# A change to a kernel

A Trainium2 kernel in raw Bass. Each change is traced through the code before it is run; then its result is given, and at the end why.

## The inputs

From the reference program:

~~~python
kernel_name = 'mk_conv_attn_hybrid_d2_conv_nchw384_r2_262ab9'
~~~

The reference program's inputs, by name, type and shape:

~~~text
x: float32 [32, 192, 32, 32]
L0_conv_w_qkv: float32 [576, 192]
L0_conv_b_qkv: float32 [576]
L0_conv_temperature: float32 [8, 1, 1]
L0_conv_w_proj: float32 [192, 192]
L0_conv_b_proj: float32 [192]
L1_attn_Wq: float32 [192, 192]
L1_attn_Wk: float32 [192, 192]
L1_attn_Wv: float32 [192, 192]
L1_ffn_W1: float32 [768, 192]
L1_ffn_b1: float32 [768]
L1_ffn_W2: float32 [192, 768]
L1_ffn_b2: float32 [192]
~~~

## The kernel

This version passes the check below. Parts that the changes do not touch are left out, as marked.

~~~python
from contextlib import ExitStack
import numpy as np
import concourse.bass as bass
from concourse import mybir
F32 = mybir.dt.float32
F16 = mybir.dt.float16
BF16 = mybir.dt.bfloat16
ALU = mybir.AluOpType
ACT = mybir.ActivationFunctionType
AX = mybir.AxisListType
RMAX = bass.bass_isa.ReduceOp.max
RADD = bass.bass_isa.ReduceOp.add
P = 128
C = 192
CH = C // 2
NTOK = 1024
TT = NTOK // P
# ... lines 18 to 21 left out
HID = 4 * C
MH = HID // P
# ... lines 24 to 75 left out
LN_PER = 26
# ... lines 77 to 92 left out
def hybrid_kernel(nc, x, wa, wb, wv, wpt, bp, temp, w3, w1, b1, w2, b2, out):
    B = x.shape[0]
    GS = B // NGROUPS
    assert GS % 2 == 0 and B - NGROUPS * GS == 2
    ctx = ExitStack()
    with ctx:
        def sb(name, shape, dt=F32):
            return ctx.enter_context(nc.sbuf_tensor(name, shape, dt))
        def sem(name):
            return ctx.enter_context(nc.semaphore(name))
# ... lines 103 to 107 left out
        epst = sb("epst", [P, TT])
        halfneg = sb("halfneg", [P, TT])
        WT = sb("WT", [CH + 1, 2, 2 * C])
        WV = sb("WV", [CH, 2, C + 1])
        WPT = sb("WPT", [CH, 2, C])
        IADD = sb("IADD", [CH + 1, 2, C])
        blockmask = sb("blockmask", [CH, 2, CH])
        tempc = sb("tempc", [CH, 2])
        W3h = sb("W3h", [P, 3, 3 * C], F16)
        W3l = sb("W3l", [P, 3, 3 * C], F16)
        W1b = sb("W1b", [P, 3, HID], F16)
# ... lines 119 to 124 stand in the diff
        Z = XT[:, :, 0:C]
        zt = sb("zt", [P, 3, NTOK], F16)
        small = zt[:, :, :].rearrange("p a b -> p (a b)").bitcast(F32)
        G = small[0:CH + 1, 0:2 * (C + 1)].rearrange("p (a b) -> p a b", a=2)
        TK = small[0:CH + 1, 386:386 + 2 * C].rearrange("p (a b) -> p a b", a=2)
        U = small[0:CH, 770:770 + 2 * C].rearrange("p (a b) -> p a b", a=2)
        LOG = small[0:CH, 1154:1154 + 2 * CH].rearrange("p (a b) -> p a b", a=2)
        NK = sb("NK", [CH, 4])
        RD = sb("RD", [CH, 2, CH])
        ATT = RD
        MT = sb("MT", [CH + 1, 2, C])
        hi_z = sb("hi_z", [P, 3 * NTOK], F16)
        QKH = hi_z[:, :].rearrange("p (a b) -> p a b", a=3)
        zcat = hi_z[:, :].rearrange("p (a b) -> p a b", a=TT)
        PROD = hi_z[0:CH + 1, :].bitcast(F32)[:, 0:4 * C].rearrange("p (a b) -> p a b", a=2)
        T0 = sb("T0", [P, 2, TT, C])
        QS0 = sb("QS0", [P, NH, NTOK], F16)
        KS0 = sb("KS0", [P, NH, NTOK], F16)
        V0 = sb("V0", [P, TT, C])
        odd = sb("odd", [P, GS * 3 * NTOK if GS * 3 * NTOK > 18432 else 18432], F16)
        QS1 = odd[:, 0:6144].rearrange("p (a b) -> p a b", a=NH)
        KS1 = odd[:, 6144:12288].rearrange("p (a b) -> p a b", a=NH)
        QKL = odd[:, 12288:15360].rearrange("p (a b) -> p a b", a=3)
        V1 = odd[:, 15360:18432].bitcast(F32).rearrange("p (a b) -> p a b", a=TT)
        QS, KS, V = [QS0, QS1], [KS0, KS1], [V0, V1]
        Z2 = odd[:, 0:GS * 3 * NTOK].rearrange("p (b h j n) -> p b h j n", b=GS, h=2, j=3)
        Y2 = odd[:, 0:GS * 3 * NTOK].bitcast(F32).rearrange("p (b h n) -> p b h n", b=GS, h=2)
        T1 = sb("T1", [P, GS, TT, C])
        T1H = T1[:, :, :, :].rearrange("p b (h t) c -> p b h (t c)", h=2)
        work = sb("work", [P, 9216])
        PS = [work[:, 0:1024].rearrange("p (a b) -> p a b", a=2), work[:, 1024:3072].rearrange("p (a b) -> p a b", a=2)]
        PTS = [work[:, 3072:5120].rearrange("p (a b) -> p a b", a=RING),
# ... lines 157 to 163 stand in the diff
        rowsum = sb("rowsum", [P, 3 * BATCH * SUMS])
        nmax = sb("nmax", [P, MAXES])
        stats = sb("stats", [P, TT, 6])
        mv = sb("mv", [P, TT, 2])
        rstd = sb("rstd", [P, TT])
        rsums = sb("rsums", [P, 3 * BATCH])
        gm1 = sb("gm1", [P, GS, MH])
# ... lines 171 to 175 left out
        W2f = scratch[:, 6336:7488].rearrange("p (a b) -> p a b", a=MH)
        W2c = scratch[:, 7488:8640].rearrange("p (a b) -> p a b", a=MH)
# ... lines 178 to 188 left out
        S = ctx.enter_context(nc.psum_tensor("S", [P, 2, 1024], F32))
        PT = [ctx.enter_context(nc.psum_tensor(f"PT{i}", [P, 512], F32)) for i in range(2)]
        OUT = ctx.enter_context(nc.psum_tensor("OUT", [P, 512], F32))
        FR = ctx.enter_context(nc.psum_tensor("FR", [P, 512], F32))
        FB = [FR[:, :], S[:, 0, 512:1024]]
        Y = [S[:, i // 2, 512 * (i % 2):512 * (i % 2) + 512] for i in range(4)]
        ZP = [FR[:, :], OUT[:, :]]
        w_in = sem("w_in")
        bias_in = sem("bias_in")
        cst_made = sem("cst_made")
# ... lines 199 to 221 left out
        t1_step = sem("t1_step")
        ln2_step = sem("ln2_step")
        rstd2_made = sem("rstd2_made")
        z2lo_made = sem("z2lo_made")
# ... lines 226 to 232 stand in the diff
        y_full = sem("y_full")
        gelu_made = sem("gelu_made")
        hhi_made = sem("hhi_made")
        hhi_copied = sem("hhi_copied")
# ... lines 237 to 247 left out
        def groups(e, body, tail):
            with e.Fori(0, NGROUPS) as g:
                with e.Fori(0, GS // 2) as p:
                    body(e.snap(g * (GS // 2) + p), p)
# ... lines 252 to 275 left out
        def alone(e):
            e.sem_inc(passed, 1)
        block = ctx.enter_context(nc.Block())
        @block.sync
        def _(sp):
            for dst, src in ((WT[0:CH + 1, 0, :], wa), (WT[0:CH, 1, :], wb), (WV[:, :, :], wv), (WPT[:, :, :], wpt),
# ... lines 282 to 288 stand in the diff
            def front(pair, u, more):
                if more:
                    sp.wait_ge(front_full, after(pair, u, FRONT_STEPS, STEPS.index("t3") + 1))
                    load_x(pair * 2 + (u + 1))
                sp.wait_ge(qklo_made, after(pair, u, 6, 6))
                for grp in range(2):
                    for r, stack, srcs in ((grp, QS, (QKH, QKL, QKH, QKL)), (2 + grp, KS, (QKH, QKH, QKL, QKL))):
                        for part in range(4):
                            sp.dma_start(stack[u % 2][32 * part:32 * part + 32, 3 * grp:3 * grp + 3, :],
                                         srcs[part][32 * r:32 * r + 32, :, :]).then_inc(stacked[grp], 16)
            def store(b, s, n):
                hf = s % 2
                sp.wait_ge(os_made, n)
                sp.dma_start(out[b].rearrange("(c p) n -> p c n", p=CH)[:, :, 512 * hf:512 * hf + 512],
                             OS[:, s, :, :]).then_inc(stored[s], 16)
            for s in range(4):
                sp.sem_inc(stored[s], 16)
            load_x(0)
            front(0, 0, True)
            def pair_body(pair, p):
                for u in range(2):
                    front(pair, u + 1, True)
            def group_tail(g):
                with sp.Fori(0, GS // 2) as b2:
                    for s in range(4):
                        store(g * GS + b2 * 2 + s // 2, s, g * (2 * GS) + b2 * 4 + (s + 3))
            groups(sp, pair_body, group_tail)
# ... lines 316 to 318 left out
            for s in range(4):
                sp.wait_ge(stored[s], 16 * (B // 2 + 1))
        @block.gpsimd
        def _(pool):
            pool.memset(ident[:, :], 0.0).then_inc(cst_made, 1)
            pool.memset(causal[:, :], 0.0).then_inc(cst_made, 1)
            pool.memset(IADD[:, :, :], 0.0).then_inc(cst_made, 1)
            pool.memset(blockmask[:, :, :], 0.0).then_inc(cst_made, 1)
# ... lines 327 to 333 stand in the diff
                               pattern=[[-1, P]], channel_multiplier=1).then_inc(cst_made, 1)
            pool.affine_select(out=IADD[0:CH, :, :], in_=IADD[0:CH, :, :], compare_op=ALU.not_equal, fill=1.0,
                               base=0, pattern=[[CH, 2], [-1, C]], channel_multiplier=1).then_inc(cst_made, 1)
# ... lines 337 to 343 stand in the diff
            pool.tensor_copy(identb[:, :], ident[:, :]).then_inc(cst_made, 1)
            pool.wait_ge(prep, 3)
            pool.partition_all_reduce(amax, sc[:, 33:36], P, RMAX).then_inc(prep_all, 1)
            pool.wait_ge(prep, 3 + 2 * NGROUPS)
# ... lines 348 to 350 left out
            def front(pair, u):
                pool.wait_ge(norm2_made, after(pair, u, 1, 1))
                pool.tensor_tensor(NK[:, :], NK[:, :], halfneg[0:CH, 0:4], ALU.pow).then_inc(rnorm_made, 1)
                pool.wait_ge(ln_step, after(pair, u, LN_PER, 16))
                pool.tensor_tensor(rstd[:, :], mv[:, :, 1], epst[:, :], ALU.add).then_inc(rstd_made, 1)
                pool.wait_ge(rstd_made, after(pair, u, 2, 1))
                pool.tensor_tensor(rstd[:, :], rstd[:, :], halfneg[:, 0:TT], ALU.pow).then_inc(rstd_made, 1)
                for hf in range(2):
                    pool.wait_ge(ln_step, after(pair, u, LN_PER, 25 + hf))
# ... lines 360 to 365 stand in the diff
                    front(pair, u + 1)
# ... lines 367 to 378 stand in the diff
                pool.wait_ge(max1_step, (g + 1) * (GS * MH + 1) + MH)
                alone(pool)
                pool.partition_all_reduce(gam1, run1, P, RMAX).then_inc(gam1_made, 1)
                pool.wait_ge(max2_step, (g + 1) * (GS * 2 + 1))
                alone(pool)
                pool.partition_all_reduce(gam2, run2, P, RMAX).then_inc(gam2_made, 1)
            groups(pool, pair_body, group_tail)
            front(LAST, 1)
        @block.tensor
# ... lines 388 to 394 stand in the diff
                FR = FB[bank_of({"g0a": "g0", "g1a": "g1"}.get(name, name))]
                if name not in ("g0", "g1"):
                    step = {"g0a": "g0", "g1a": "g1"}.get(name, name)
                    i = STEPS.index(step)
# ... lines 399 to 404 left out
                if name.startswith("xt"):
# ... lines 406 to 408 left out
                    for t in range(2):
                        cols = slice((2 * k + t) * P, (2 * k + t + 1) * P)
                        o = t * (C + 1)
                        tr(FR[:, o:o + CH + 1], X[0:CH + 1, 0, cols], ident[0:CH + 1, 0:CH + 1])
                        last = tr(FR[:, o + CH + 1:o + C + 1], X[0:CH, 1, cols], ident[0:CH, 0:CH])
                elif name in ("g0a", "g0", "g1a", "g1"):
                    c0, m = (0, CH + 1) if name[1] == "0" else (CH + 1, CH)
                    o = 0
                    for t in (range(0, 4) if name.endswith("a") else range(4, 8)):
                        last = mm(FR[0:m, o:o + C + 1], XT[:, t, c0:c0 + m], XT[:, t, :],
                                  start=(t == 0), stop=(t == TT - 1))
                    if name.endswith("a"):
                        return
                elif name in ("wg0", "wg1"):
                    c0, m = (0, CH + 1) if name == "wg0" else (CH + 1, CH)
                    mm(FR[0:m, 0:2 * C], G[0:CH + 1, 0, c0:c0 + m], WT[0:CH + 1, 0, :], start=True, stop=False)
                    last = mm(FR[0:m, 0:2 * C], G[0:CH, 1, c0:c0 + m], WT[0:CH, 1, :], start=False, stop=True)
                elif name == "na":
# ... lines 427 to 430 left out
                    for j in range(2):
                        for c, m in ((0, CH + 1), (1, CH)):
                            last = mm(FR[0:CH, 256 + CH * j:256 + CH * j + CH], WT[0:m, c, CH * j:CH * j + CH],
                                      TK[0:m, c, CH * j:CH * j + CH], start=(c == 0), stop=(c == 1))
                elif name == "rb":
                    pe.wait_ge(xsoft, after(pair, u, XSOFT, 2))
                    last = mm(FR[0:CH, 0:C], ones[0:CH, :], RD[:, :, :].rearrange("p a b -> p (a b)"),
                              start=True, stop=True)
                elif name == "u":
                    pe.wait_ge(xsoft, after(pair, u, XSOFT, XSOFT))
                    for j in range(2):
                        last = mm(FR[0:CH, C * j:C * j + C], ATT[:, j, :], WPT[:, j, :], start=True, stop=True)
                elif name == "mt":
                    for c, c0, m in ((0, 0, CH + 1), (1, CH + 1, CH)):
                        for j in range(2):
                            last = mm(FR[0:m, C * c:C * c + C], WV[:, j, c0:c0 + m], U[:, j, :],
                                      start=(j == 0), stop=(j == 1))
                elif name[0] == "t":
                    k = int(name[1:])
                    for t in range(2):
                        cols = slice((2 * k + t) * P, (2 * k + t + 1) * P)
                        mm(FR[:, C * t:C * t + C], X[0:CH + 1, 0, cols], MT[0:CH + 1, 0, :], start=True, stop=False)
                        last = mm(FR[:, C * t:C * t + C], X[0:CH, 1, cols], MT[0:CH, 1, :], start=False, stop=True)
                elif name[0] == "z":
# ... lines 455 to 457 left out
                    last = turn_z(FR, k)
                elif name.startswith("qk"):
                    i = int(name[2:])
                    m, hf = i // 2, i % 2
                    for j in range(3):
                        for w in (W3h, W3l):
                            last = mm(FR, w[:, j, P * m:P * m + P], zt[:, j, 512 * hf:512 * hf + 512],
                                      start=(j == 0 and w is W3h), stop=(j == 2 and w is W3l))
                else:
                    k = int(name[1:])
                    for t in range(2):
                        for j in range(3):
                            for w in (W3h, W3l):
                                last = mm(FR[:, C * t:C * t + C], zt[:, j, (2 * k + t) * P:(2 * k + t + 1) * P],
                                          w[:, j, 2 * C:3 * C], start=(j == 0 and w is W3h),
                                          stop=(j == 2 and w is W3l))
                last.then_inc(front_full, 1)
            def turn_z(bank, k):
                v = bank.bitcast(F16).rearrange("p (j n) -> p j n", j=4)
                for t in range(2):
                    for j in range(3):
                        last = tr(v[:, j, P * t:P * t + P], zcat[:, 2 * k + t, P * j:P * j + P], ident16[:, :])
# ... lines 480 to 485 stand in the diff
                for n in range(LAST_SLOT + 1):
                    if n < U2:
                        u, h, qt = n // UNITS, 3 * (n % UNITS // 24) + n % 6 // 2, qtile(n)
# ... lines 489 to 494 left out
                        for c0 in range(0, w, 512):
                            mm(S[:, n % 2, c0:min(w, c0 + 512)], q, KS[u][:, h, c0:min(w, c0 + 512)],
                               start=True, stop=c0 + 512 < w)
                        mm(S[:, n % 2, w - P:w], identb[:, :], causal[:, :], start=False,
                           stop=True).then_inc(scores_full, 1)
                    for i, (_, kind, m, c0, k) in chunks_at(n):
                        bank = PT[i % 2]
                        if kind == "p" and c0 == 0:
                            pe.wait_ge(exp_made, of_pair(pair, U2, m + 1))
                        if kind == "p":
                            if i >= 2:
                                pe.wait_ge(pt_free[i % 2], of_pair(pair, PT_PER, i // 2))
                            for j in range(c0, c0 + k):
                                last = tr(bank[:, P * (j - c0):P * (j - c0) + P], PS[m % 2][:, m // 2 % 2, P * j:P * j + P],
                                          ident[:, :])
                            last.then_inc(pt_full[i % 2], 1)
                    for k in triples_at(n):
# ... lines 512 to 521 left out
                        for j in range(qt + 1):
                            for hh in range(3):
                                h = 3 * grp + hh
                                last = mm(OUT[32 * hh:32 * hh + 32, o:o + P],
                                          V[u][:, j, D * h:D * h + D], PTS[k % 2][:, unit_of(k, hh) // 2 % RING, P * j:P * j + P],
                                          start=(j == 0), stop=(j == qt), tile_position=(0, 32 * hh))
                        last.then_inc(pv_made, 1)
                    for i, (_, kind, j, _, _) in chunks_at(n):
                        if kind == "o":
                            pe.wait_ge(pt_free[i % 2], of_pair(pair, PT_PER, i // 2))
                            pe.wait_ge(oT_made, of_pair(pair, NB2, j + 1))
                            for q in range(BATCH):
                                last = tr(PT[i % 2][:, CH * q:CH * q + CH], oT[:, P * q:P * q + P],
                                          ident[0:CH, 0:CH])
                            last.then_inc(pt_full[i % 2], 1)
                    fronts_at(n, lambda name, u: front_part(name, pair, u + 1), SLOTS.items(), fronts)
            def ffn1(rhs, bank, i):
                for j in range(3):
                    last = mm(bank, W1b[:, j, P * (i % 6):P * (i % 6) + P], rhs[:, j, :],
                              start=(j == 0), stop=(j == 2))
                return last
            def turn_out(src, hf):
                for c in range(2):
                    for t in range(4):
                        o = 512 * c + P * t
                        last = tr(S[0:CH, hf, o:o + P], src(t, c), ident[:, :])
                return last
            def pair_body(pair, p):
                attention(pair, 2)
            def group_tail(g):
                nb = g + 1
                pe.wait_ge(t1_step, nb * (GS // 2 * 3 * NB2))
                for i in range(2):
                    pe.wait_ge(front_free[i], nb * (GS * FRONT_FREES[i]) + FRONT_FREES[i])
# ... lines 556 to 584 stand in the diff
                        i = MH * hf + m
                        pe.wait_ge(gelu_made, ab * 12 + (i + 1))
                        ffn1(Z2[:, b, hf], Y[i % 4], m).then_inc(y_full, 1)
                def y2(ab, hf):
                    pe.wait_ge(hlo_made, ab * MH + 3 * (hf + 2))
                    alone(pe)
                    for tp in range(2 * hf, 2 * hf + 2):
                        pe.wait_ge(y2_made, ab * 4 + (tp + 1))
                        for t in range(2):
                            o = P * (2 * (tp % 2) + t)
                            for m in range(MH):
                                for part in range(2):
                                    last = mm(PT[tp % 2][:, C * t:C * t + C], HS[:, hf, part, m, o:o + P], W2b[:, m, :],
                                              start=(m == 0 and part == 0), stop=(m == MH - 1 and part == 1))
                        last.then_inc(y2_full, 1)
                y(0, g * GS, 0)
                with pe.Fori(0, GS - 1) as b:
                    ab = pe.snap(g * GS + b)
                    y(b, ab, 1)
                    y2(ab, 0)
                    y(pe.snap(b + 1), pe.snap(ab + 1), 0)
# ... lines 606 to 610 left out
                with pe.Fori(0, GS // 2) as b2:
                    ab = pe.snap(g * GS + b2 * 2)
# ... lines 613 to 616 left out
                pe.wait_ge(os_made, nb * (2 * GS) + 2)
# ... lines 618 to 620 left out
            for u in range(2):
                for hf in range(2):
                    pe.wait_ge(os_made, 4 * LAST + 2 * u + hf + 1)
                    turn_out(lambda t, c: T1[:, u, 4 * hf + t, CH * c:CH * c + CH], hf).then_inc(ot_full, 1)
        @block.scalar
        def _(act):
            A = nc.scalar.activation
# ... lines 628 to 634 stand in the diff
                FR = FB[bank_of(name)] if name in STEPS else None
                if name in ("g0a", "g1a", "na", "rb"):
                    return
                if name == "xexp":
                    act.wait_ge(xsoft, after(pair, u, XSOFT, 6))
                    for j in range(2):
                        A(ATT[:, j, :], LOG[:, j, :], ACT.Exp, bias=xmax[:, j:j + 1],
# ... lines 642 to 646 left out
                if name.startswith("xt"):
                    k = int(name[2:])
                    o = A(XT[:, 2 * k:2 * k + 2, :], FR[:, 0:2 * (C + 1)].rearrange("p (t c) -> p t c", t=2), ACT.Copy)
                elif name in ("g0", "g1"):
                    c, m = int(name[1]), CH + 1 - int(name[1])
                    o = A(G[0:m, c, :], FR[0:m, 0:C + 1], ACT.Copy)
                elif name in ("wg0", "wg1"):
                    c, m = int(name[2]), CH + 1 - int(name[2])
                    wait_freed(act, pair, u, name, 1)
                    o = A(TK[0:m, c, :], FR[0:m, C:2 * C], ACT.Copy)
                elif name == "u":
                    o = A(U[:, :, :], FR[0:CH, 0:2 * C].rearrange("p (a b) -> p a b", a=2), ACT.Copy)
                elif name[0] == "t":
                    k = int(name[1:])
                    o = A(T0[:, f, 2 * k:2 * k + 2, :], FR[:, 0:2 * C].rearrange("p (a b) -> p a b", a=2), ACT.Copy)
                elif name[0] == "z":
                    k = int(name[1:])
                    v = FR.bitcast(F16).rearrange("p (j n) -> p j n", j=4)
                    o = A(zt[:, :, 256 * k:256 * k + 256], v[:, 0:3, :], ACT.Copy)
                elif name.startswith("qk"):
                    i = int(name[2:])
                    A(QKH[:, i // 2, 512 * (i % 2):512 * (i % 2) + 512], FR, ACT.Copy,
                      scale=qkback).then_inc(qkhi_made, 1)
                    return
                else:
                    k = int(name[1:])
                    o = A(V[f][:, 2 * k:2 * k + 2, :], FR[:, 0:2 * C].rearrange("p (a b) -> p a b", a=2), ACT.Copy,
# ... lines 674 to 679 left out
            def attention(pair, fronts):
                for n in range(LAST_SLOT + 1):
                    for j in batches_at(n, OT_AT):
# ... lines 683 to 685 left out
                        A(oT[:, :], OUT[0:CH, :], ACT.Copy).then_inc(oT_made, 1)
                    if n < U2:
# ... lines 688 to 692 left out
                        A(PS[n % 2][:, n // 2 % 2, 0:w], S[:, n % 2, 0:w], ACT.Exp, bias=nmax[:, n % MAXES:n % MAXES + 1],
                          accum_out=rowsum[:, sum_col(n):sum_col(n) + 1]).then_inc(exp_made, 1)
                    for i, c in chunks_at(n):
                        if by_act(i, c):
                            pt_copy(act, lambda o, x: A(o, x, ACT.Copy), pair, i)
                    fronts_at(n, lambda name, u: front_part(name, pair, u + 1), order, fronts)
            def put_out(s, full):
                act.wait_ge(ot_full, full)
                A(OS[:, s, :, :], S[0:CH, s % 2, :].rearrange("p (c n) -> p c n", c=2), ACT.Copy).then_inc(os_made, 1)
# ... lines 702 to 725 stand in the diff
                    for i in range(12):
                        act.wait_ge(y_full, ab * 12 + (i + 1))
                        if i % 2 == 0:
                            act.wait_ge(hlo_made, ab * MH + (i // 2 + 1))
                        A(H[:, i % MH, :], Y[i % 4], ACT.Gelu, bias=rb1[:, i % MH:i % MH + 1],
                          scale=r1).then_inc(gelu_made, 1)
                        if i % MH == 4:
                            hf = i // MH
                            act.wait_ge(gelu_made, ab * 12 + (MH * hf + 8))
                            alone(act)
                            act.wait_ge(y2_full, ab * 4 + (2 * hf + 2))
                            A(HS[:, hf, 0, 2:4, :], H[:, 2:4, :], ACT.Copy).then_inc(hhi_copied, 1)
                with act.Fori(0, GS // 2) as b2:
                    a2 = act.snap(g * (GS // 2) + b2)
# ... lines 740 to 750 left out
        def _(dve):
            v = nc.vector
            dve.wait_ge(w_in, 16 * 10)
            dve.sem_inc(max1_step, MH)
            dve.sem_inc(y2_made, 2)
            qk = W3f[:, :, 0:2 * C].rearrange("p j (m s d) -> p j m s d", m=3, s=2)
            kinds = (qk[:, :, :, 0, :], qk[:, :, :, 1, :], W3f[:, :, 2 * C:3 * C])
            for i, w in enumerate(kinds):
                v.tensor_reduce(sc[:, 33 + i:34 + i], w, AX.XY if i == 2 else AX.XYZ, ALU.max,
                                apply_absolute_value=True).then_inc(prep, 1)
            g1 = HID // NGROUPS
            g2 = C // NGROUPS
            for g in range(NGROUPS):
                v.tensor_reduce(sc[:, 36 + g:37 + g], W1f[:, :, g1 * g:g1 * g + g1], AX.XY, ALU.add).then_inc(prep, 1)
            for g in range(NGROUPS):
                v.tensor_reduce(sc[:, 41 + g:42 + g], W2f[:, :, g2 * g:g2 * g + g2], AX.XY, ALU.add).then_inc(prep, 1)
            chain = [3 + 2 * NGROUPS]
            def link(ins):
                chain[0] += 1
                ins.then_inc(prep, 1)
                dve.wait_ge(prep, chain[0])
# ... lines 772 to 777 left out
            link(v.tensor_scalar(qkprod, amax[:, 0:1], amax[:, 1:2], 1.0 / (WTOP * WTOP * float(np.sqrt(C))),
                                 ALU.mult, ALU.mult))
            link(v.reciprocal(wscale, amax))
            link(v.tensor_scalar(wscale, wscale, WTOP, None, ALU.mult))
            link(v.tensor_scalar(vback, amax[:, 2:3], 1.0 / WTOP, None, ALU.mult))
            for i, w in enumerate(kinds):
                link(v.tensor_scalar(w, w, wscale[:, i:i + 1], None, ALU.mult))
            link(v.tensor_copy(W3h[:, :, :], W3f[:, :, :]))
            link(v.tensor_tensor(W3l[:, :, :], W3f[:, :, :], W3h[:, :, :], ALU.subtract))
            dve.wait_ge(prep_all, 2)
            link(v.tensor_scalar(sum1, sum1, 1.0 / (2 * g1 * C), None, ALU.mult))
            link(v.tensor_scalar(sum2, sum2, 1.0 / (g2 * HID), None, ALU.mult))
            link(v.memset(W1b[:, :, :], 0.0))
            link(v.memset(W2b[:, :, :], 0.0))
            for wf, wc, wbin, gs, means in ((W1f, W1c, W1b, g1, sum1), (W2f, W2c, W2b, g2, sum2)):
                for g in range(NGROUPS):
                    cols = slice(gs * g, gs * g + gs)
                    link(v.tensor_scalar(wc[:, :, cols], wf[:, :, cols], means[:, g:g + 1], None, ALU.is_lt))
# ... lines 796 to 803 stand in the diff
                    for t in tiles:
                        v.bn_stats(stats[:, t, :], src(t)).then_inc(step, 1)
                    for i, t in enumerate(tiles):
                        dve.wait_ge(step, step_base + (2 * tiles[0] + i + 1))
                        alone(dve)
                        v.bn_aggr(mv[:, t, :], stats[:, t, :]).then_inc(step, 1)
                elif part == "norm":
                    dve.wait_ge(rs_sem, rs_value)
                    for t in tiles:
                        v.tensor_scalar(Z[:, t, :], src(t), mv[:, t, 0:1], rstd[:, t:t + 1], ALU.subtract,
                                        ALU.mult).then_inc(step, 1)
                else:
                    dve.wait_ge(step, step_base + 16 + tiles[-1] + 1)
                    ts = slice(tiles[0], tiles[-1] + 1)
                    v.tensor_copy(zcat[:, ts, 0:C], Z[:, ts, :]).then_inc(step, 1)
            def front_part(name, pair, u):
# ... lines 820 to 822 left out
                if name in ("wg0", "wg1"):
# ... lines 824 to 828 left out
                    v.tensor_tensor(PROD[0:m, c, :], FR[0:m, 0:2 * C], WT[0:m, c, :], ALU.mult).then_inc(free, 1)
# ... lines 830 to 833 left out
                elif name == "rdiag":
                    dve.wait_ge(rnorm_made, after(pair, u, 1, 1))
                    v.tensor_tensor(RD[:, :, :], ident[0:CH, 0:CH].unsqueeze(1).broadcast_to([CH, 2, CH]),
                                    NK[:, 2:4].unsqueeze(2).broadcast_to([CH, 2, CH]), ALU.mult).then_inc(xsoft, 1)
                    v.tensor_tensor(rqt, NK[:, 0:2], tempc[:, :], ALU.mult).then_inc(xsoft, 1)
                elif name == "logits":
                    dve.wait_ge(front_full, after(pair, u, FRONT_STEPS, STEPS.index("rb") + 1))
                    dve.wait_ge(xsoft, after(pair, u, XSOFT, 2))
                    for j in range(2):
                        v.scalar_tensor_tensor(out=LOG[:, j, :], in0=LOG[:, j, :], scalar=rqt[:, j:j + 1],
                                               in1=FR[0:CH, CH * j:CH * j + CH],
                                               op0=ALU.mult, op1=ALU.mult).then_inc(xsoft, 1)
# ... lines 846 to 848 left out
                    dve.sem_inc(free, 1)
                    v.tensor_reduce(xmax, LOG, AX.X, ALU.max, negate=True).then_inc(xsoft, 1)
                elif name == "attn":
# ... lines 852 to 854 left out
                    for j in range(2):
                        v.tensor_scalar(ATT[:, j, :], ATT[:, j, :], xrec[:, j:j + 1], None,
                                        ALU.mult).then_inc(xsoft, 1)
# ... lines 858 to 863 left out
                elif name.startswith("ln"):
                    tiles = range(4, 8) if name.endswith("1") else range(4)
                    if name.startswith("ln_stats"):
                        for t in tiles[0] // 2, tiles[2] // 2:
                            wait_freed(dve, pair, u, f"t{t}")
                    layer_norm(lambda t: T0[:, f, t, :], ln_step, after(pair, u, LN_PER, 0), rstd_made,
                               after(pair, u, 2, 2), name[3:].rstrip("01"), tiles)
                elif name.startswith("qk"):
# ... lines 872 to 874 left out
                    v.scalar_tensor_tensor(out=QKL[:, i // 2, cols], in0=FR, scalar=qkback,
                                           in1=QKH[:, i // 2, cols], op0=ALU.mult,
                                           op1=ALU.subtract).then_inc(qklo_made, 1)
                    dve.wait_ge(qklo_made, after(pair, u, 6, i + 1))
                    dve.sem_inc(free, 1)
            order = list(SLOTS.items()) + [a for a in SMALL_SLOTS.items() if a[0] != "xexp"]
            order.sort(key=lambda a: a[1])
            for name, _ in order:
                front_part(name, 0, 0)
            later = sorted([(name, at + name.startswith("qk")) for name, at in order], key=lambda a: a[1])
            def add_to_t1(pair, slot, i, j):
                base = of_pair(pair, 3 * NB2, 3 * j)
                dve.wait_ge(pt_full[i % 2], of_pair(pair, PT_PER, i // 2 + 1))
                n = 3 * BATCH
                u, grp, qts = j // (NB2 // 2), j % (NB2 // 2) // 2, batch_tiles(j)
                ts, cols = slice(qts[0], qts[-1] + 1, 2), slice(CH * grp, CH * grp + CH)
                t1 = T1[:, slot + u, ts, cols]
                v.reciprocal(rsums[:, :], rowsum[:, n * (j % SUMS):n * (j % SUMS) + n]).then_inc(t1_step, 1)
                dve.wait_ge(t1_step, base + 1)
                v.tensor_tensor(t1.rearrange("p t (h d) -> p t h d", h=3),
                                PT[i % 2][:, 0:BATCH * CH].rearrange("p (t h d) -> p t h d", t=BATCH, h=3),
                                rsums[:, :].rearrange("p (t h) -> p t h", t=BATCH).unsqueeze(3).broadcast_to(
                                    [P, BATCH, 3, D]), ALU.mult).then_inc(t1_step, 1)
                dve.wait_ge(t1_step, base + 2)
                dve.sem_inc(pt_free[i % 2], 1)
                v.tensor_tensor(t1, t1, T0[:, u, ts, cols], ALU.add).then_inc(t1_step, 1)
            def attention(pair, fronts, slot):
                for n in range(LAST_SLOT + 2):
                    if n < U2:
                        dve.wait_ge(scores_full, of_pair(pair, U2, n + 1))
                        v.tensor_reduce(nmax[:, n % MAXES:n % MAXES + 1], S[:, n % 2, 0:P * (qtile(n) + 1)], AX.X, ALU.max,
# ... lines 906 to 913 left out
            def pair_body(pair, p):
                attention(pair, 2, p * 2)
            def group_tail(g):
# ... lines 917 to 943 stand in the diff
                q0 = g * 4
                v.tensor_scalar(ge, gam1, Q_EPS, None, ALU.add).then_inc(quant1_step, 1)
                dve.wait_ge(quant1_step, q0 + 1)
                v.reciprocal(gr, ge).then_inc(quant1_step, 1)
                dve.wait_ge(quant1_step, q0 + 2)
                v.tensor_scalar(r1, gr, QB, None, ALU.mult).then_inc(quant1_step, 1)
                dve.wait_ge(quant1_step, q0 + 3)
                v.tensor_scalar(rb1, B1[:, :], r1, None, ALU.mult).then_inc(quant1_step, 1)
                def split_h(ab, hf):
                    for p in range(3):
                        ms = slice(2 * p, 2 * p + 2)
                        hi, lo = HS[:, hf, 0, ms, :], HS[:, hf, 1, ms, :]
                        dve.wait_ge(gelu_made, ab * 12 + (MH * hf + 2 * p + 6))
                        if p == 0:
                            alone(dve)
                            dve.wait_ge(y2_full, ab * 4 + (2 * hf + 2))
                        if p == 1:
                            alone(dve)
                            dve.wait_ge(hhi_copied, ab * 2 + (hf + 1))
                        else:
                            v.tensor_scalar(hi, H[:, ms, :], QB - Q_EPS, None, ALU.min).then_inc(hhi_made, 1)
                            dve.wait_ge(hhi_made, ab * 4 + (2 * hf + p // 2 + 1))
                        v.scalar_tensor_tensor(out=lo, in0=H[:, ms, :], scalar=QB - Q_EPS, in1=hi, op0=ALU.min,
                                               op1=ALU.subtract).then_inc(hlo_made, 1)
                def put_y2(b, ab, hf):
                    for tp in range(2 * hf, 2 * hf + 2):
                        dve.wait_ge(y2_full, ab * 4 + (tp + 5))
                        o = 2 * C * (tp % 2)
                        v.tensor_tensor(Y2[:, b, tp // 2, o:o + 2 * C].rearrange("p (a c) -> p a c", a=2),
                                        PT[tp % 2][:, 0:2 * C].rearrange("p (a c) -> p a c", a=2),
                                        B2[:, :].unsqueeze(1).broadcast_to([P, 2, C]), ALU.add).then_inc(y2_made, 1)
                def max_y2(b, ab, hf):
                    dve.wait_ge(y2_made, ab * 4 + (2 * hf + 4))
                    alone(dve)
                    v.tensor_reduce(gm[:, b, hf:hf + 1], Y2[:, b, hf], AX.X, ALU.max,
                                    apply_absolute_value=True).then_inc(max2_step, 1)
# ... lines 980 to 994 left out
                dve.wait_ge(max2_step, nb * (2 * GS) + g)
                v.tensor_reduce(run2, gm[:, :, :], AX.XY, ALU.max).then_inc(max2_step, 1)
                dve.wait_ge(gam2_made, nb)
# ... lines 998 to 1001 left out
                v.tensor_scalar(c2, ge2, (QB - Q_EPS) / QB, None, ALU.mult).then_inc(quant2_step, 1)
                v.tensor_scalar(c2n, ge2, -(QB - Q_EPS) / QB, None, ALU.mult).then_inc(quant2_step, 1)
                dve.wait_ge(quant2_step, q0 + 4)
                v.tensor_scalar(r2, gr2, QB, None, ALU.mult).then_inc(quant2_step, 1)
                dve.wait_ge(quant2_step, q0 + 5)
                alone(dve)
                with dve.Fori(0, GS // 2) as b2:
                    for u in range(2):
# ... lines 1010 to 1015 left out
                        for hf in range(2):
                            dve.wait_ge(o_step, ab * 4 + (hf + 1))
                            v.scalar_tensor_tensor(out=OT[:, 2 * u + hf, :], in0=OT[:, 2 * u + hf, :], scalar=r2,
                                                   in1=T1H[:, b, hf, :], op0=ALU.mult, op1=ALU.add).then_inc(o_step, 1)
# ... lines 1020 to 1025 left out
    (x, wqkv, bqkv, temp, wp, bp, wq, wk, wv, w1, b1, w2, b2) = [np.asarray(a) for a in (
        x, L0_conv_w_qkv, L0_conv_b_qkv, L0_conv_temperature, L0_conv_w_proj, L0_conv_b_proj, L1_attn_Wq,
        L1_attn_Wk, L1_attn_Wv, L1_ffn_W1, L1_ffn_b1, L1_ffn_W2, L1_ffn_b2)]
# ... lines 1029 to 1054 left out
~~~

## The check

Each version is built for the chip and then run in the instruction-level simulator with its race detector on. The run must end, and the outputs must be finite and agree with the reference within bounds. A version can fail by a data race, a semaphore race, a deadlock, NaN or inf, wrong values, a read of memory that it has not written, or a refusal by the build. The simulator fills memory that was never written with NaN and refuses most reads of bytes that still belong to an earlier tile.

## Change 1, to the kernel above

~~~diff
--- before.py
+++ after.py
@@ -119,6 +119,8 @@
         W2b = sb("W2b", [P, MH, C], F16)
         B1 = sb("B1", [P, MH])
         B2 = sb("B2", [P, C])
+        B1S = sb("B1S", [P, HID], BF16)
+        onesb = sb("onesb", [P, 1], BF16)
         sc = sb("sc", [P, 64])
         X = sb("X", [CH + 1, 2, NTOK])
         XT = sb("XT", [P, TT, C + 1])
@@ -157,7 +159,7 @@
                work[:, 5120:9216].rearrange("p (a b) -> p a b", a=RING)]
         H = work[:, 0:512 * MH].rearrange("p (m n) -> p m n", m=MH)
         HS = work[:, 512 * MH:512 * 3 * MH].bitcast(F16).rearrange("p (h s m n) -> p h s m n", h=2, s=2, m=MH)
-        JUNK = work[:, 0:NTOK * MH].rearrange("p (a b) -> p a b", a=MH)
+        BF = work[:, 0:HID]
         OS = work[0:CH, 0:4096].rearrange("p (s c n) -> p s c n", s=4, c=2)
         OT = work[:, 4096:4096 + 4 * 4 * C].rearrange("p (s n) -> p s n", s=4)
         oT = sb("oT", [CH, BATCH * P])
@@ -226,7 +228,9 @@
         z2t_full = sem("z2t_full")
         z2t_made = sem("z2t_made")
         y1_full = sem("y1_full")
-        abs_made = sem("abs_made")
+        z2_normed = sem("z2_normed")
+        z2_rounded = sem("z2_rounded")
+        bias_parts_in = sem("bias_parts_in")
         max1_step = sem("max1_step")
         gam1_made = sem("gam1_made")
         quant1_step = sem("quant1_step")
@@ -282,7 +286,10 @@
                              (tempc[:, :], temp), (W3f[:, :, :], w3), (W1f[:, :, :], w1), (B1[:, :], b1),
                              (W2f[:, :, :], w2), (B2[:, :], b2)):
                 sp.dma_start(dst, src).then_inc(w_in, 16)
-            sp.wait_ge(cst_made, 11)
+            sp.wait_ge(cst_made, 13)
+            for row in (0, 64, 96):
+                sp.dma_start(BF[row:row + 1, :].rearrange("r (m p) -> r m p", m=MH),
+                             b1.rearrange("p m -> m p").unsqueeze(0)).then_inc(bias_parts_in, 16)
             sp.dma_start(IADD[CH:CH + 1, 0, :], bp).then_inc(bias_in, 16)
             def load_x(b):
                 sp.dma_start(X[0:CH, :, :], x[b].rearrange("(c p) n -> p c n", p=CH)).then_inc(x_in, 16)
@@ -327,7 +334,9 @@
             pool.memset(ones[:, :], 1.0).then_inc(cst_made, 1)
             pool.memset(halfneg[:, :], -0.5).then_inc(cst_made, 1)
             pool.memset(epst[:, :], LN_EPS).then_inc(cst_made, 1)
-            pool.wait_ge(cst_made, 7)
+            pool.memset(onesb[:, :], 1.0).then_inc(cst_made, 1)
+            pool.memset(BF, 0.0).then_inc(cst_made, 1)
+            pool.wait_ge(cst_made, 9)
             pool.affine_select(out=ident[:, :], in_=ident[:, :], compare_op=ALU.not_equal, fill=1.0, base=0,
                                pattern=[[-1, P]], channel_multiplier=1).then_inc(cst_made, 1)
             pool.affine_select(out=causal[:, :], in_=causal[:, :], compare_op=ALU.is_ge, fill=MASKED, base=0,
@@ -337,7 +346,7 @@
             bm = blockmask[:, :, :].rearrange("p m (h d) -> p m h d", d=XD)
             pool.affine_select(out=bm, in_=bm, compare_op=ALU.is_ge, fill=MASKED, base=0,
                                pattern=[[0, 2], [-XD, CH // XD], [0, XD]], channel_multiplier=1).then_inc(cst_made, 1)
-            pool.wait_ge(cst_made, 11)
+            pool.wait_ge(cst_made, 13)
             pool.affine_select(out=bm, in_=bm, compare_op=ALU.is_ge, fill=MASKED, base=XD - 1,
                                pattern=[[0, 2], [XD, CH // XD], [0, XD]], channel_multiplier=-1).then_inc(cst_made, 1)
             pool.tensor_copy(ident16[:, :], ident[:, :]).then_inc(cst_made, 1)
@@ -360,6 +369,7 @@
                     ts = slice(4 * hf, 4 * hf + 4)
                     pool.tensor_tensor(zcat[:, ts, C:2 * C], Z[:, ts, :], zcat[:, ts, 0:C],
                                        ALU.subtract).then_inc(zlo_made, 1)
+            pool.sem_inc(z2_normed, TT)
             front(0, 0)
             def pair_body(pair, p):
                 for u in range(2):
@@ -367,12 +377,20 @@
             def group_tail(g):
                 with pool.Fori(0, GS) as b:
                     ab = pool.snap(g * GS + b)
-                    pool.wait_ge(ln2_step, ab * LN_PER + 16)
+                    pool.wait_ge(ln2_step, ab * 16 + 16)
                     pool.tensor_tensor(rstd[:, :], mv[:, :, 1], epst[:, :], ALU.add).then_inc(rstd2_made, 1)
                     pool.wait_ge(rstd2_made, ab * 2 + 1)
                     pool.tensor_tensor(rstd[:, :], rstd[:, :], halfneg[:, 0:TT], ALU.pow).then_inc(rstd2_made, 1)
+                    pool.wait_ge(rstd2_made, ab * 2 + 2)
+                    alone(pool)
                     for hf in range(2):
-                        pool.wait_ge(ln2_step, ab * LN_PER + (25 + hf))
+                        pool.wait_ge(z2_rounded, ab * 2 + (hf + 1))
+                        alone(pool)
+                        for t in range(4 * hf, 4 * hf + 4):
+                            pool.tensor_scalar(Z[:, t, :], T1[:, b, t, :], mv[:, t, 0:1], rstd[:, t:t + 1], ALU.subtract,
+                                               ALU.mult).then_inc(z2_normed, 1)
+                    for hf in range(2):
+                        pool.wait_ge(z2_rounded, ab * 2 + (hf + 3))
                         ts = slice(4 * hf, 4 * hf + 4)
                         pool.tensor_tensor(zcat[:, ts, C:2 * C], Z[:, ts, :], zcat[:, ts, 0:C],
                                            ALU.subtract).then_inc(z2lo_made, 1)
@@ -388,7 +406,7 @@
         def _(pe):
             mm = nc.tensor.matmul
             tr = nc.tensor.transpose
-            pe.wait_ge(cst_made, 14)
+            pe.wait_ge(cst_made, 16)
             pe.wait_ge(w_in, 16 * 10)
             pe.wait_ge(w_ready, 1)
             def front_part(name, pair, u):
@@ -480,6 +498,7 @@
                 return last
             pe.sem_inc(ot_full, 4)
             pe.sem_inc(y2_full, 4)
+            pe.sem_inc(z2t_full, 4)
             for name in SLOTS:
                 front_part(name, 0, 0)
             def attention(pair, fronts):
@@ -556,29 +575,34 @@
                 for st in stacked:
                     pe.wait_ge(st, nb * (GS * STACKS) + STACKS)
                 alone(pe)
-                def turn_z2(ab):
-                    for k in range(4):
-                        if k % 2 == 0:
-                            pe.wait_ge(z2lo_made, ab * 2 + (k // 2 + 1))
-                        if k >= 2:
-                            pe.wait_ge(z2t_made, ab * 4 + (k - 1))
-                        turn_z(ZP[k % 2], k).then_inc(z2t_full, 1)
-                def y1(b, ab):
+                def turn_z2(ab, k):
+                    if k % 2 == 0:
+                        pe.wait_ge(z2lo_made, ab * 2 + (k // 2 + 1))
+                    if k >= 2:
+                        pe.wait_ge(z2t_made, ab * 4 + (k - 1))
+                    turn_z(ZP[k % 2], k).then_inc(z2t_full, 1)
+                def y1(b, ab, ab1):
                     for m in range(MH):
                         if m == 0:
                             pe.wait_ge(z2t_made, ab * 4 + 4)
                             alone(pe)
-                        pe.wait_ge(abs_made, ab * MH + (m + 1))
+                        pe.wait_ge(max1_step, ab * MH + g + (m + MH - 1))
+                        alone(pe)
                         for hf in range(2):
-                            last = ffn1(Z2[:, b, hf], S[:, m % 2, 512 * hf:512 * hf + 512], m)
+                            bank = S[:, m % 2, 512 * hf:512 * hf + 512]
+                            mm(bank, B1S[:, P * m:P * m + P], onesb[:, :].broadcast_to([P, 512]), start=True, stop=False)
+                            for j in range(3):
+                                last = mm(bank, W1b[:, j, P * m:P * m + P], Z2[:, b, hf, j, :], start=False, stop=(j == 2))
                         last.then_inc(y1_full, 1)
-                turn_z2(g * GS)
+                        if ab1 is not None and 1 <= m <= 4:
+                            turn_z2(ab1, m - 1)
+                for k in range(4):
+                    turn_z2(g * GS, k)
                 with pe.Fori(0, GS - 1) as b:
                     ab = pe.snap(g * GS + b)
-                    y1(b, ab)
-                    turn_z2(pe.snap(ab + 1))
-                y1(GS - 1, g * GS + (GS - 1))
-                pe.wait_ge(abs_made, nb * (GS * MH) + 2)
+                    y1(b, ab, pe.snap(ab + 1))
+                y1(GS - 1, g * GS + (GS - 1), None)
+                pe.wait_ge(max1_step, nb * (GS * MH) + g + MH)
                 alone(pe)
                 def y(b, ab, hf):
                     for m in range(MH):
@@ -628,7 +652,7 @@
             act.wait_ge(w_ready, 1)
             act.sem_inc(os_made, 2)
             act.sem_inc(hlo_made, 3)
-            act.sem_inc(abs_made, 2)
+            act.sem_inc(z2_rounded, 2)
             act.sem_inc(gelu_made, 4)
             def front_part(name, pair, u):
                 f = u % 2
@@ -702,24 +726,23 @@
             def pair_body(pair, p):
                 attention(pair, 2)
             def group_tail(g):
+                def round_z2(ab):
+                    act.wait_ge(z2t_full, ab * 4 + 4)
+                    for hf in range(2):
+                        act.wait_ge(z2_normed, ab * 8 + (4 * hf + 12))
+                        alone(act)
+                        A(zcat[:, 4 * hf:4 * hf + 4, 0:C], Z[:, 4 * hf:4 * hf + 4, :], ACT.Copy).then_inc(z2_rounded, 1)
                 def put_z2(b, ab):
                     for k in range(4):
-                        act.wait_ge(z2t_full, ab * 4 + (k + 1))
+                        act.wait_ge(z2t_full, ab * 4 + (k + 5))
                         alone(act)
                         zv = ZP[k % 2].bitcast(F16).rearrange("p (j n) -> p j n", j=4)
                         A(Z2[:, b, k // 2, :, 256 * (k % 2):256 * (k % 2) + 256], zv[:, 0:3, :],
                           ACT.Copy).then_inc(z2t_made, 1)
-                def abs_y1(ab):
-                    for m in range(MH):
-                        act.wait_ge(y1_full, ab * MH + (m + 1))
-                        act.wait_ge(max1_step, ab * MH + g + (m + 1))
-                        A(JUNK[:, m, :], S[:, m % 2, :], ACT.Abs, bias=B1[:, m:m + 1]).then_inc(abs_made, 1)
-                put_z2(0, g * GS)
-                with act.Fori(0, GS - 1) as b:
+                with act.Fori(0, GS) as b:
                     ab = act.snap(g * GS + b)
-                    abs_y1(ab)
-                    put_z2(act.snap(b + 1), act.snap(ab + 1))
-                abs_y1(g * GS + (GS - 1))
+                    round_z2(ab)
+                    put_z2(b, ab)
                 act.wait_ge(quant1_step, (g + 1) * 4)
                 with act.Fori(0, GS) as b:
                     ab = act.snap(g * GS + b)
@@ -796,8 +819,13 @@
                     link(v.scalar_tensor_tensor(out=wbin[:, :, cols], in0=wf[:, :, cols], scalar=means[:, g:g + 1],
                                                 in1=wc[:, :, cols], op0=ALU.is_gt, op1=ALU.subtract))
             dve.wait_ge(prep_all, 3)
-            dve.wait_ge(cst_made, 14)
+            dve.wait_ge(cst_made, 16)
             dve.wait_ge(bias_in, 16)
+            dve.wait_ge(bias_parts_in, 48)
+            tops = BF.bitcast(BF16).rearrange("p (n two) -> p n two", two=2)[:, :, 1]
+            link(v.tensor_tensor(BF[64:P, :], BF[64:P, :], tops[64:P, :], ALU.subtract))
+            link(v.tensor_tensor(BF[96:P, :], BF[96:P, :], tops[96:P, :], ALU.subtract))
+            link(v.tensor_copy(B1S[:, :], tops))
             v.memset(X[CH:CH + 1, 0, :], 1.0).then_inc(w_ready, 1)
             def layer_norm(src, step, step_base, rs_sem, rs_value, part, tiles=range(TT)):
                 if part == "stats":
@@ -917,27 +945,34 @@
                 nb = g + 1
                 for st in stacked:
                     dve.wait_ge(st, nb * (GS * STACKS) + STACKS)
-                def norm2(b, ab, part, tiles):
-                    layer_norm(lambda t: T1[:, b, t, :], ln2_step, ab * LN_PER, rstd2_made, ab * 2 + 2, part, tiles)
-                def max_y1(b, ab, ms):
-                    for m in ms:
-                        dve.wait_ge(abs_made, ab * MH + (m + 3))
-                        v.tensor_reduce(gm1[:, b, m:m + 1], JUNK[:, m, :], AX.X, ALU.max).then_inc(max1_step, 1)
-                halves = (range(4), range(4, 8))
-                for part, tiles in (("stats", range(TT)), ("norm", range(TT)), ("round", halves[0]), ("round", halves[1])):
-                    norm2(0, g * GS, part, tiles)
-                with dve.Fori(0, GS - 1) as b:
+                def stats2(b, tiles):
+                    for t in tiles:
+                        v.bn_stats(stats[:, t, :], T1[:, b, t, :]).then_inc(ln2_step, 1)
+                def aggregate2(ab):
+                    dve.wait_ge(z2_normed, ab * 8 + 8)
+                    dve.wait_ge(ln2_step, ab * 16 + 8)
+                    alone(dve)
+                    for t in range(TT):
+                        v.bn_aggr(mv[:, t, :], stats[:, t, :]).then_inc(ln2_step, 1)
+                def max_y1(b, ab, m):
+                    dve.wait_ge(y1_full, ab * MH + (m + 1))
+                    alone(dve)
+                    v.tensor_reduce(gm1[:, b, m:m + 1], S[:, m % 2, :], AX.X, ALU.max,
+                                    apply_absolute_value=True).then_inc(max1_step, 1)
+                for b in range(2):
+                    stats2(b, range(TT))
+                    aggregate2(g * GS + b)
+                with dve.Fori(0, GS - 2) as b:
                     ab = dve.snap(g * GS + b)
-                    b1, ab1 = dve.snap(b + 1), dve.snap(ab + 1)
-                    norm2(b1, ab1, "stats", range(TT))
-                    max_y1(b, ab, range(2))
-                    dve.wait_ge(z2t_full, ab * 4 + 4)
-                    alone(dve)
-                    norm2(b1, ab1, "norm", range(TT))
-                    norm2(b1, ab1, "round", halves[0])
-                    norm2(b1, ab1, "round", halves[1])
-                    max_y1(b, ab, range(2, MH))
-                max_y1(GS - 1, g * GS + (GS - 1), range(MH))
+                    for m in range(MH):
+                        max_y1(b, ab, m)
+                        if 1 <= m <= 2:
+                            stats2(dve.snap(b + 2), range(4 * m - 4, 4 * m))
+                        if m == 3:
+                            aggregate2(dve.snap(ab + 2))
+                for b in range(GS - 2, GS):
+                    for m in range(MH):
+                        max_y1(b, g * GS + b, m)
                 dve.wait_ge(max1_step, nb * (GS * MH) + g + MH)
                 v.tensor_reduce(run1, gm1[:, :, :], AX.XY, ALU.max).then_inc(max1_step, 1)
                 dve.wait_ge(gam1_made, nb)
~~~

### Trace

1. Hunks in order:
 - Adds `B1S` [P,768] BF16 and `onesb` [P,1].
 - `BF = work[:, 0:HID]` replaces `JUNK`.
 - `abs_made` is replaced by `z2_normed`, `z2_rounded` and `bias_parts_in`.
 - sync: waits `cst_made` 13, then sends three DMAs of `b1` into rows 0, 64 and 96 of `BF`.
 - gpsimd: two more memsets and shifted counts; it seeds `z2_normed` with 8. Its tail normalises T1 into `Z`, and the `ln2_step` stride becomes 16.
 - PE: seeds `z2t_full` with 4. `y1` gets a bias matmul and waits on `max1_step`; the next batch's transposes are interleaved at m=1..4.
 - ACT: seeds `z2_rounded` with 2, rounds Z into zcat, and drops the Abs pass.
 - DVE: splits the bias, runs statistics two batches ahead, and takes max|S| from PSUM.

2. `cst_made`: there were 7 memsets, now 9. The four affine selects reach 13. The second `bm` select, `ident16` and `identb` reach 16. All waits (9, 13, 16) agree.

3. Bias DMAs. `sp.wait_ge(cst_made, 13)` covers `pool.memset(BF, 0.0)`. Source and destination are both [1,6,128]; the source steps 6 elements, which means short descriptors but only 768 per DMA. DVE waits 48, the sum of all three, so no partial count can pass. Whether `scratch` shares `work` is in lines left out, and so is not decided here.

4. Bias split. `tops` is the upper half of each fp32 word. Row 0 keeps top(b1). Rows 64 and 96 become b1-top. Row 96 is subtracted once more. `B1S` therefore holds three 8-bit parts and zeros elsewhere, and a K=128 contraction with ones sums them to b1. Both SBUF inputs of each subtraction start in the same quadrant (2 or 3), and each step is a `link` with its wait. `w_ready` comes afterwards, and ACT and PE wait for it, so PS writes over `BF` come later. All rows of `B1S` and `onesb` are written before any read; `onesb` is covered by `cst_made` 16.

5. Is the new accumulation sound? `mm(bank, B1S..., start=True, stop=False)` covers a whole 512-column bank, then three F16 matmuls follow with start=False. The Trainium skill's PSUM page says the first clears the bank's bits and the later ones add. The two banks of `S[:, m % 2]` hold one group each. Interleaved `turn_z` writes FR or OUT, never S, and only after the group at m has stopped.

6. `max1_step`: seed 6, then 6 per batch, plus 1 per group. PE at m waits 6ab+g+m+5, which means m-1 maxima of this batch are done, hence slot m-2 was read. At ab=0, m=0 the wait is 5, met by the seed. m=2 waits 7, so max 0 is done. Batch 1, m=0 waits 11, so five of batch 0 including m=4 are done, and slot 0 is free. m=1 waits 12, so m=5 is done. The group-end wait nb·GS·6+g+6 is exact, and the gpsimd `max1_step` wait equals it plus one. DVE never reads a bank that PE is writing.

7. gpsimd norm. `ln2_step` gets 8 stats + 8 aggregates per batch. For ab=0 gpsimd waits 16. It reads `mv` and makes rstd with self-waits 1 and 2. Norm half hf waits `z2_rounded` 2ab+hf+1: 1 and 2 are met by the seed at ab=0; at ab=1, 3 and 4 mean ACT has read batch 0's halves of Z. The operands are all SBUF, legal for gpsimd. T1 writes by DVE precede `ln2_step`.

8. ACT rounding. For ab=0 it waits `z2t_full` 4 (seed) and `z2_normed` 12 and 16 (8+4, 8+8). zcat shares `hi_z` with QKH; could the stack DMAs still be reading it? DVE waits on `stacked` at the start of its tail, before any stats; `ln2_step` leads to gpsimd, then `z2_normed`, then ACT. The chain orders it. PE's last front reads of zcat were observed by ACT when it copied zt. For ab=1, `z2t_full` 8 means batch 0's four transposes are done. Closed by `act.wait_ge(z2t_full, ab * 4 + 4)`.

9. Low part: gpsimd waits `z2_rounded` 2ab+hf+3, which is this batch's round. It then writes zcat columns C:2C; earlier transposes are covered through ACT. PE waits `z2lo_made` 2ab+1 and +2. `put_z2` waits 4ab+k+5, matching the seed of 4.

10. `mv` reuse: `aggregate2(ab)` waits `z2_normed` 8ab+8, all norms of earlier batches. Trips: the prefix does 0 and 1; loop b=0 does stats of 2 at m=1 (tiles 0-3) and m=2 (4-7), and aggregates at m=3; the last trip, b=GS-3, aggregates GS-1. Each batch is covered once.

11. Same-engine reuse without a wait: `aggregate2(0)` reads `stats`, then `stats2(1)` writes it; gpsimd's low part reads Z, then the next batch's norm overwrites it. Both are write-after-read on one engine. The PSUM page describes a strict FIFO, and the vector page's measured danger is read-after-write. On gpsimd each core serves its own 16 partitions in sequence, and both instructions use the same partitions. The remaining doubt is how strictly the detector counts this.

12. Deadlock? PE in y1(ab), m=1, waits for batch ab+1's low part. That needs aggregate(ab+1), issued in the previous trip at m=3 or in the prefix; norm(ab+1), needing round(ab); and round(ab+1), needing put_z2(ab), which ended before m=0. None needs a maximum of the current batch. DVE at m=3 waits norm(ab+1), equally free. k=2,3 need put_z2(ab+1) of k=0,1, which ACT does next. FR and OUT are free, since m=0 waited `z2t_made` 4ab+4. No cycle.

13. Next group: DVE's front writes of mv and Z follow maxima that depend on every norm, round and transpose. Removing Abs leaves no printed wait on `abs_made`.

14. Space. Printed buffers with GS=6: weights and masks 23,328; X to hi_z 28,960; T0, QS0, KS0 and V0 43,008; odd, T1 and work 110,592; oT 2,048. Sum 207,936 bytes; constants and small tiles add about 2,400, new ones 1,538, near 211,900 against about 212,800. It appears to fit, though some sizes are left out.

15. Values: max|S+b1| is unchanged up to fp32 rounding. Norm and rounding are the same operations on other engines.

16. Weighing: no certain fault follows from the printed lines. Residual risks are the unseen `scratch` placement, the detector's view of step 11, and space. The riskiest new access is ACT's write of zcat over QKH, closed by the chain from DVE's `stacked` wait to `z2_normed`. The forecast is a pass.

Verdict before the run: it passes the check (chance of passing: 77 in 100).

### Result

The version was refused by the build.

~~~text
ValueError: Your last dimension for in_b1 ap.ap=[[1, 6], [6, 128]] isn't contiguous! This results in O(n) DMAs for 1 element each. Fix or silence with `dma_start(..., allow_slow_non_contiguous=True)` or `with nc.allow_non_contiguous_dma(reason=...)`, which add [1, 1] padding
  line 1087, in kernel: hybrid_kernel(nc, *args, out)
  line 283, in hybrid_kernel: @block.sync
  line 291, in _: sp.dma_start(BF[row:row + 1, :].rearrange("r (m p) -> r m p", m=MH),
~~~

## Trying a fix

Step 3 of the trace read the source as stepping 6 elements but took that only as short descriptors. The message's `ap.ap=[[1, 6], [6, 128]]` is that access: its last dimension has 128 elements at step 6, which the build refuses. The fix lets the DMA read `b1` contiguously, and the reorder happens on the chip.

~~~diff
--- before.py
+++ after.py
@@ -289,6 +289,6 @@
             sp.wait_ge(cst_made, 13)
             for row in (0, 64, 96):
-                sp.dma_start(BF[row:row + 1, :].rearrange("r (m p) -> r m p", m=MH),
-                             b1.rearrange("p m -> m p").unsqueeze(0)).then_inc(bias_parts_in, 16)
+                sp.dma_start(BF[row:row + 1, :],
+                             b1[:, :].unsqueeze(0).rearrange("r p m -> r (p m)")).then_inc(bias_parts_in, 16)
             sp.dma_start(IADD[CH:CH + 1, 0, :], bp).then_inc(bias_in, 16)
             def load_x(b):
@@ -826,5 +826,6 @@
             link(v.tensor_tensor(BF[64:P, :], BF[64:P, :], tops[64:P, :], ALU.subtract))
             link(v.tensor_tensor(BF[96:P, :], BF[96:P, :], tops[96:P, :], ALU.subtract))
-            link(v.tensor_copy(B1S[:, :], tops))
+            link(v.tensor_copy(B1S[:, :].rearrange("q (m p) -> q m p", m=MH),
+                               tops.rearrange("q (p m) -> q m p", m=MH)))
             v.memset(X[CH:CH + 1, 0, :], 1.0).then_inc(w_ready, 1)
             def layer_norm(src, step, step_base, rs_sem, rs_value, part, tiles=range(TT)):
~~~

Each DMA now moves one contiguous run of 768 elements. Both subtractions are elementwise, so the stored order does not matter to them; the final copy takes element 6p+m of `tops` to column 128m+p of `B1S`, as `y1` slices it. No count and no byte of space changes. The remaining risk lies in what the refusal hid: where the left-out `scratch` sits relative to `BF`, the total space, and the write-after-read cases of step 11. Chance of passing: 74 in 100.

The patched version failed with a data race.

~~~text
RaceCondition: Single-core race (core 0)
WRITE(stats) without proper synchronization with prior op READ(stats) which is DVE instruction #1038, but this WRITE is only synchronized with DVE instructions through #1037.
Prior Instruction I-9424 : DVE BNStatsAggregate out=[dt.float32@mv_set:[[16, 128], [1, 2]]] in=[dt.float32@stats_set:[[48, 128], [1, 6]]]  update:S[ln2_step]++1
Current Instruction I-9432 : DVE BNStats out=[dt.float32@stats_set:[[48, 128], [1, 6]]] in=[dt.float32@T1_set+1536:[[9216, 128], [1, 192]]]  update:S[ln2_step]++1
~~~

### A second try, on top of the first

The first try's fault is gone: the build accepts the contiguous DMA, and a race that the refusal hid now shows. It is the first case of step 11. `aggregate2(g * GS)` issues `bn_aggr`, DVE instruction #1038, which reads the six values of tile 0 in `stats`. Then `stats2(1, ...)` writes those values from `T1_set+1536`, batch 1 at 8 x 192 elements. The last self-wait, `ln2_step` at `ab * 16 + 8`, counts only the `bn_stats` of batch 0, hence synchronisation through #1037. The change's `for b in range(2)` brought the two together; the first trip of the `Fori` repeats the reuse at m == 1, behind `aggregate2(1)`. A repair must wait for all eight aggregates before the next statistics. At the end of `aggregate2` one wait at `ab * 16 + 16` serves both places.

~~~diff
--- before.py
+++ after.py
@@ -956,4 +956,6 @@
                     for t in range(TT):
                         v.bn_aggr(mv[:, t, :], stats[:, t, :]).then_inc(ln2_step, 1)
+                    dve.wait_ge(ln2_step, ab * 16 + 16)
+                    alone(dve)
                 def max_y1(b, ab, m):
                     dve.wait_ge(y1_full, ab * MH + (m + 1))
~~~

Each batch adds 8 + 8 to `ln2_step`, so the wait counts exactly through the last `bn_aggr`, whose completion needs nothing later; no cycle arises. The other case of step 11, `Z` on gpsimd, is ordered by the self-wait on `rstd2_made` at `ab * 2 + 1`, since that add follows the earlier low part. No space is added. What remains is a further fault in later parts of the group that the race hid. Chance of passing: 80 in 100.

The patched version passed the check.

The run confirms both patches together under the check; the patched version was not run on a chip. The contiguous DMA and the on-chip reorder remove the strided DMA access, and the wait orders the reuse of `stats`. "A repair must wait for all eight aggregates" is too strong: `stats[:, t, :]` needs only the aggregate of tile t. A wait before the first `stats2` of each batch could serve instead.

## Why change 1 failed

The rule comes from the build's message: in raw Bass, a DMA whose last dimension is not contiguous, here 128 elements at step 6, is refused unless the call or an enclosing `nc.allow_non_contiguous_dma` allows it. Before the change, `(B1[:, :], b1)` read `b1` in its own order, with step 1 last.

The second rule is the race detector's: a write by a compute instruction needs an observed completion of an earlier compute instruction's read of the same bytes, even on one engine, as here on DVE. Before the change, norms of a batch on DVE waited for `rstd2_made`, which gpsimd raised only after `ln2_step` had counted every aggregate. The next batch's statistics came after that wait. The change moved the norms to gpsimd, and DVE lost this wait between two batches.

On a chip. The build refuses this version, so no program exists and nothing reaches a chip.

The trace in hindsight. Step 3 reached the place and closed it. It wrote that "the source steps 6 elements, which means short descriptors but only 768 per DMA". The arithmetic was right, but the step assumed that a small count makes the pattern acceptable, without asking whether the build takes a strided last dimension with no permission given. The closing list of step 16 left it out of the residual risks.

Step 11 found the second fault and leaned towards excusing it: `stats2(1)` overwrites `stats` behind `aggregate2(0)` with no completion wait, and the step rested on the vector page's measured danger being read-after-write. A measurement in one direction does not establish the other. Step 16 did keep "the detector's view of step 11" as a risk, and the first try's run showed that the detector objects. For the other case in step 11, `Z` on gpsimd, the printed code has a wait that the step did not name: `rstd2_made` at `ab * 2 + 1`, raised by an add that follows the earlier low part. The patched version passed with no edit there.

The forecast of a pass went wrong first at step 3, and would have gone wrong at step 11.

To carry over. When a change to a raw Bass kernel adds a DMA from a transposed view, write out its step and count pairs; if the last dimension holds many elements at a step above 1, expect a refusal unless the code gives the permission that the message names. When it moves work to another engine, look for the reuse of a buffer that the moved work's waits used to order.
